# A change to a kernel

A Trainium2 kernel in raw Bass. Each change is traced through the code before it is run; then its result is given, and at the end why.

## The inputs

From the reference program:

~~~python
kernel_name = 'mk_adaln_d2_jaxref_r8_ef5b47'
~~~

The reference program's inputs, by name, type and shape:

~~~text
L0_attn_x: float32 [4, 512, 128]
L0_attn_W_q: float32 [128, 128]
L0_attn_W_dkv: float32 [128, 32]
L0_attn_W_uk: float32 [32, 128]
L0_attn_W_uv: float32 [32, 128]
L0_attn_W_o: float32 [128, 128]
L0_attn_ln_gamma: float32 [32]
L0_attn_ln_beta: float32 [32]
L0_ffn_Wr: float32 [128, 8]
L0_ffn_br: float32 [8]
L0_ffn_W1: float32 [8, 128, 256]
L0_ffn_b1: float32 [8, 256]
L0_ffn_W2: float32 [8, 256, 128]
L0_ffn_b2: float32 [8, 128]
L0_c: float32 [4, 128]
L0_wmod: float32 [128, 768]
L1_attn_w_attn: float32 [384, 128]
L1_attn_b_attn: float32 [384]
L1_attn_la_attn: float32 [32, 128]
L1_attn_lb_attn: float32 [384, 32]
L1_attn_w_proj: float32 [128, 128]
L1_attn_b_proj: float32 [128]
L1_attn_la_proj: float32 [32, 128]
L1_attn_lb_proj: float32 [128, 32]
L1_ffn_Wr: float32 [128, 8]
L1_ffn_W1: float32 [8, 128, 512]
L1_ffn_b1: float32 [8, 512]
L1_ffn_W2: float32 [8, 512, 128]
L1_ffn_b2: float32 [8, 128]
L1_c: float32 [4, 128]
L1_wmod: float32 [128, 768]
~~~

## The kernel

This version passes the check below. Parts that the changes do not touch are left out, as marked.

~~~python
from contextlib import ExitStack
import numpy as np
import concourse.bass as bass
from concourse import mybir
ALU = mybir.AluOpType
ACT = mybir.ActivationFunctionType
AX = mybir.AxisListType.X
F32 = mybir.dt.float32
BF16 = mybir.dt.bfloat16
U32 = mybir.dt.uint32
LAYERS = 2
B, T, C = 4, 512, 128
# ... lines 13 to 15 left out
NH, HD = 16, 8
GH = 4
NG = NH // GH
STEPS = B * NG
# ... lines 20 to 39 left out
def build(nc, a, out):
    with ExitStack() as ctx:
        def sb(name, shape, dt=F32):
            return ctx.enter_context(nc.sbuf_tensor(name, shape, dt))
        def sem(name):
            return ctx.enter_context(nc.semaphore(name))
# ... lines 46 to 48 left out
        hT = sb("hT", [P, B * T])
# ... lines 50 to 53 left out
        before = sb("before", [P, P], BF16)
# ... lines 55 to 60 left out
        cT = sb("cT", [P, LAYERS * B])
        silu = sb("silu", [P, 3, LAYERS * B])
        modT = sb("modT", [P, LAYERS, 6, B])
        gates = sb("gates", [P, LAYERS * B, 2, C])
# ... lines 65 to 69 left out
        wqkv = sb("wqkv", [P, 3 * C])
# ... lines 71 to 74 left out
        bqk = sb("bqk", [P, 2])
        bv = sb("bv", [P, C])
        bproj = sb("bproj", [1, C])
        wo = sb("wo", [P, LAYERS, C])
        wr = sb("wr", [P, LAYERS, NE])
# ... lines 80 to 82 left out
        b1 = [sb(f"b1_{L}", [P, NE, FC[L]]) for L in range(LAYERS)]
# ... lines 84 to 96 left out
        parts = sb("parts", [P, 2, 3, T], BF16)
# ... lines 98 to 106 left out
        rot = sb("rot", [P, 2, T])
        full = sb("full", [P, 2, T])
        gT = sb("gT", [NE, T])
        pw = sb("pw", [P, P_SLOTS, T])
        wmod = pw[:, 0:3, :].rearrange("p a (b n) -> p (a b n)", b=1).rearrange("p (l n) -> p l n", l=LAYERS)
# ... lines 112 to 150 left out
        scr_m = nc.dram_tensor("scr_m", (B, NG, 48, P), BF16, kind="Internal").ap()
        ld_x = [sem(f"ld_x{b}") for b in range(B)]
        ld_small, ld_mod, ld_attn, ld_moe = sem("ld_small"), sem("ld_mod"), sem("ld_attn"), sem("ld_moe")
        ld_latent = sem("ld_latent")
        ld_exp = [sem(f"ld_exp{k}") for k in range(W_SLOTS)]
        tails, pool_init = sem("tails"), sem("pool_init")
        act_silu, dve_silu, setup = sem("act_silu"), sem("dve_silu"), sem("setup")
        swapped, factors, updated = sem("swapped"), sem("factors"), sem("updated")
        pair_full = sem("pair_full")
        bank_full = sem("bank_full")
        ln_stat, ln_mv, ln_ve, ln_rstd = sem("ln_stat"), sem("ln_mv"), sem("ln_ve"), sem("ln_rstd")
# ... lines 162 to 168 stand in the diff
        m_out, m_in = [sem(f"m_out{g}") for g in range(NG)], [sem(f"m_in{g}") for g in range(NG)]
        weights, pv_done, pv_copied = sem("weights"), sem("pv_done"), sem("pv_copied")
        o_step, oT_ready, gated, x_done = sem("o_step"), sem("oT_ready"), sem("gated"), sem("x_done")
        logits_read, route_step, exp_in, exp_out = sem("logits_read"), sem("route_step"), sem("exp_in"), sem("exp_out")
        gate_ready, gT_ready, acc_step, hidden0 = sem("gate_ready"), sem("gT_ready"), sem("acc_step"), sem("hidden0")
        acc_started = sem("acc_started")
        chosen, pos_ready, gsplit, xsplit = sem("chosen"), sem("pos_ready"), sem("gsplit"), sem("xsplit")
        slots_ready, slotsT_ready = sem("slots_ready"), sem("slotsT_ready")
        buf_ready, slot_w_ready = sem("buf_ready"), sem("slot_w_ready")
        hidden1, yT_ready, y_turned, y_split = sem("hidden1"), sem("yT_ready"), sem("y_turned"), sem("y_split")
        summed, stored = sem("summed"), sem("stored")
# ... lines 180 to 184 left out
        n_mod = 16 * (2 + LAYERS)
        n_small = 16 * (len(SMALL) - 2)
        wq_in = a["L0_attn_W_q"]
        attn_loads = [
            (wq[:, 0, :], wq_in), (wuk[:, 0, :], a["L0_attn_W_uk"]), (wuv[:], a["L0_attn_W_uv"]),
            (wdkv[:], a["L0_attn_W_dkv"]), (lnlat[:], a["lnlat"]), (wqkv[:], a["w_attnT"]),
            (la_attn[:], a["L1_attn_la_attn"]), (lb_attn[:], a["lb_attnT"]), (la_proj[:], a["L1_attn_la_proj"]),
            (lb_proj[:], a["lb_projT"]), (bqk[:], a["bqk"]), (bv[:], a["bv"]), (bproj[:], a["bproj"]),
# ... lines 193 to 204 left out
        def _(sp):
            xv = a["L0_attn_x"].rearrange("b (i p) c -> b p i c", p=P)
            for n in SMALL[:2]:
                sp.dma_start(smalls[n][:], a[n]).then_inc(ld_mod, 16)
            for L in range(LAYERS):
                sp.dma_start(wmod[:, L, :], a[f"L{L}_wmod"]).then_inc(ld_mod, 16)
            for b in range(B):
                sp.dma_start(x[:, b * NI:(b + 1) * NI, :], xv[b]).then_inc(ld_x[b], 16)
            for dst, src in attn_loads[:5]:
                sp.dma_start(dst, src).then_inc(ld_latent, 16)
            for n in SMALL[2:]:
                sp.dma_start(smalls[n][:], a[n]).then_inc(ld_small, 16)
            for dst, src in attn_loads[5:]:
                sp.dma_start(dst, src).then_inc(ld_attn, 16)
            sp.wait_ge(ld_small, n_small)
            for b in range(B):
                for tile_, scr in ((tail_q, scr_q), (tail_k, scr_k)):
                    for h0 in (0, NH // 2):
                        sp.dma_start(scr[b, h0:h0 + NH // 2, MAX_ROW:HALF, :], tile_[:]).then_inc(tails, 16)
            sp.dma_start(w1_0, a["L0_ffn_W1"].rearrange("e p n -> p e n")).then_inc(ld_moe, 16)
            for e in range(NE):
                sp.dma_start(w2_0[:, e], a["L0_ffn_W2"][e].rearrange("(k p) n -> p k n", p=P)).then_inc(ld_moe, 16)
            def load_expert(e):
                k = e % W_SLOTS
                if e >= W_SLOTS:
                    sp.wait_ge(y_split, 5 * (e - W_SLOTS + 1))
                sp.dma_start(w1_1[:, k, :], a["L1_ffn_W1"][e]).then_inc(ld_exp[k], 16)
                sp.dma_start(w2_1[:, k], a["L1_ffn_W2"][e].rearrange("(k p) n -> p k n", p=P))\
# ... lines 233 to 239 stand in the diff
            def load_operands(L, b):
                sp.wait_ge(scr_done[0][b], 96 * (L + 1))
                sp.wait_ge(scr_done[1][b], 96 * (L + 1))
                for g in range(NG):
                    gs = L * STEPS + b * NG + g
                    if gs >= 2 * NG:
                        sp.wait_ge(pv_done, gs - 2 * NG + 1)
                    for par in range(2):
                        heads = slice(g * GH + par, (g + 1) * GH, 2)
                        rows = slice(par * HALF, (par + 1) * HALF)
                        sp.dma_start(qop[rows, b % 2, 2 * g:2 * g + 2, :],
                                     scr_q[b, heads].rearrange("h r t -> r h t")).then_inc(op_loaded[b % 2][g], 16)
                        sp.dma_start(kop[rows, b % 2, heads, :],
                                     scr_k[b, heads].rearrange("h r t -> r h t")).then_inc(op_loaded[b % 2][g], 16)
            for L in range(LAYERS):
                write_parts(L, 0)
                if L == 0:
                    sp.wait_ge(tails, 16 * 4 * B)
                    sp.wait_ge(pool_init, 4)
# ... lines 259 to 262 left out
                if L == 1:
                    sp.wait_ge(acc_step, B * NE * NI)
# ... lines 265 to 272 left out
            for b in range(B):
                sp.wait_ge(x_done, (2 * LAYERS - 1) * B + b + 1)
                sp.dma_start(ov[b], x[:, b * NI:(b + 1) * NI, :]).then_inc(stored, 16)
            sp.wait_ge(stored, 16 * B)
        @block.gpsimd
        def _(pool):
# ... lines 279 to 284 left out
            def stat(L, half, b):
                n = (2 * L + half) * B + b
                pool.wait_ge(ln_mv, NI * (n + 1))
                nc.gpsimd.tensor_scalar(ve[:, b, :], mv[:, b, :, 1], EPS, None, ALU.add).then_inc(ln_ve, 1)
                pool.wait_ge(ln_ve, n + 1)
                nc.gpsimd.tensor_tensor(rstd[:, b, :], ve[:, b, :], negh[:], ALU.pow).then_inc(ln_rstd, 1)
            def lat(b):
                pool.wait_ge(lat_mv, NI * (b + 1))
                nc.gpsimd.tensor_scalar(lve[:], lmv[:, :, 1], EPS, None, ALU.add).then_inc(lat_ve, 1)
                pool.wait_ge(lat_ve, b + 1)
                nc.gpsimd.tensor_tensor(lrstd[:], lve[:], negh[:], ALU.pow).then_inc(lat_rstd, 1)
            def max_turn(L, s):
                b, g = divmod(s, NG)
                gs = L * STEPS + s
# ... lines 299 to 301 left out
                src = scr_m[b, g].rearrange("(r part k) q -> r part k q", r=2, part=3)
                for par in range(2):
                    row = par * HALF + MAX_ROW
                    pool.dma_start(qop[row:row + 3, b % 2, 2 * g:2 * g + 2, :].rearrange("p j (i q) -> p (j i) q", i=NI),
                                   src[par]).then_inc(m_in[g], 16)
            work = dict(stat=stat, lat=lat, max_turn=max_turn)
# ... lines 308 to 311 left out
        def _(act):
            nb = [0]
            def next_bank():
                nb[0] += 1
                act.wait_ge(bank_full, nb[0])
                return bank[(nb[0] - 1) % 3]
            def modulation():
                act.wait_ge(ld_mod, n_mod)
                nc.scalar.activation(silu[:, 0, :], cT[:], ACT.Exp, scale=-1.0).then_inc(act_silu, 1)
            def turn(L, half, b):
                src = next_bank()
                act.wait_ge(setup, 2)
                nc.scalar.activation(hT[:, b * T:(b + 1) * T], src[:], ACT.Identity,
                                     scale=modT[:, L, 3 * half + 1, b:b + 1],
                                     bias=modT[:, L, 3 * half, b:b + 1]).then_inc(h_ready, 1)
            def lat_turn(b):
                src = next_bank()
# ... lines 329 to 334 stand in the diff
                if u == 0 and gs >= 2:
                    act.wait_ge(pv_done, gs - 1)
                nc.scalar.activation(pw[:, (s % 2) * ST_UNITS + u, :], src[:], ACT.Exp, scale=SCALE)\
                    .then_inc(weights, 1)
            def max_turn(L, s):
                src = next_bank()
                gs = L * STEPS + s
                if gs >= 2:
                    gp = gs - 2
                    act.wait_ge(m_out[gp % NG], 16 * (gp // NG + 1))
                nc.scalar.activation(mT[:, s % 2, :], src[0:48, :].bitcast(BF16)[:, 0:P], ACT.Copy)\
                    .then_inc(m_copied, 1)
            def out_turn(L, b):
                src = next_bank()
                nc.scalar.activation(oT[:], src[:], ACT.Copy).then_inc(oT_ready, 1)
            def weigh_copy(L, s):
                gs = L * STEPS + s
                act.wait_ge(pv_done, gs + 1)
                if gs == 0:
                    act.wait_ge(factors, 4 * LAYERS)
                if gs >= 2:
                    act.wait_ge(o_step, 2 * (gs - 1))
                nc.scalar.activation(oT4[:, gs % 2, :], pvb[:], ACT.Copy).then_inc(pv_copied, 1)
            def route_exp(L, b):
# ... lines 359 to 364 left out
            def hidden(n):
# ... lines 366 to 368 left out
                for f in range(FC[0]):
                    src = next_bank()
                    nc.scalar.activation(pw[:, (n % 3) * FC[0] + f, :], src[:], ACT.Relu,
                                         bias=b1[0][:, e, f:f + 1]).then_inc(hidden0, 1)
            def dispatch(b, k):
                src = next_bank()
                nc.scalar.activation(bufT[:, k * 4:(k + 1) * 4, b, :],
                                     src[:, 0:4 * CAPACITY].rearrange("p (e n) -> p e n", e=4), ACT.Identity,
                                     scale=modT[:, 1, 4, b:b + 1], bias=modT[:, 1, 3, b:b + 1])\
                    .then_inc(buf_ready, 1)
            def slots_turn(b, i):
                src = next_bank()
                nc.scalar.activation(slotsT[b][:, :, i * P:(i + 1) * P],
                                     src[0:CAPACITY, :].bitcast(BF16).rearrange("p (e n) -> p e n", e=NE),
                                     ACT.Copy).then_inc(slotsT_ready, 1)
            def expert_hidden(e):
                for f in range(FC[1]):
                    src = next_bank()
                    nc.scalar.activation(hid1[:, e % 2, f, :], src[:, 0:B * CAPACITY], ACT.Relu,
                                         bias=b1[1][:, e, f:f + 1]).then_inc(hidden1, 1)
            def expert_out(e):
                src = next_bank()
# ... lines 391 to 397 stand in the diff
                    work[name](*at)
        @block.tensor
        def _(pe):
            mm = nc.tensor.matmul
            np_, nb = [0], [0]
            pair_read, bank_read = [None, None], [None, None, None]
            def next_pair(*reader):
                n = np_[0] % 2
                np_[0] += 1
                if pair_read[n]:
                    pe.wait_ge(*pair_read[n])
                pair_read[n] = reader
                return pair[n]
            def next_bank(*reader):
                n = nb[0] % 3
                nb[0] += 1
                if bank_read[n]:
                    pe.wait_ge(*bank_read[n])
                bank_read[n] = reader
                return bank[n]
            def modulation():
                pe.wait_ge(ld_mod, n_mod)
                pe.wait_ge(dve_silu, 4)
                u = next_pair(setup, 1)
                for L in range(LAYERS):
                    for j in range(6):
                        last = mm(u[:, 0, L * 24 + j * B:L * 24 + (j + 1) * B], wmod[:, L, j * C:(j + 1) * C],
                                  silu[:, 2, L * B:(L + 1) * B], start=True, stop=True)
                last.then_inc(pair_full, 1)
            def gate_factors(L):
                u = next_pair(factors, 4 * L + 4)
                gw = wmod[:, L, :].rearrange("p (j k c) -> p k j c", j=2, k=3)[:, 2]
                for b in range(B):
                    last = mm(u[:, b // 2, (b % 2) * 256:(b % 2 + 1) * 256], silu_bc[:, L * B + b, :], gw,
                              start=True, stop=True)
                last.then_inc(pair_full, 1)
            def low_rank():
                pe.wait_ge(ld_attn, n_attn)
                u = next_pair(updated, 2)
                mm(u[:, 0, 0:3 * C], la_attn[:], lb_attn[:], start=True, stop=True)
                mm(u[:, 1, 0:C], la_proj[:], lb_proj[:], start=True, stop=True).then_inc(pair_full, 1)
            def turn(L, half, b):
# ... lines 440 to 442 left out
                dst = next_bank(h_ready, n + 1)
# ... lines 444 to 446 left out
                last.then_inc(bank_full, 1)
            def lat(b):
# ... lines 449 to 451 left out
                u = next_pair(lat_copied, b + 1)
                pe.wait_ge(h_ready, b + 1)
                for i in range(NI):
                    last = mm(u[:, 0, i * LAT:(i + 1) * LAT], hT[:, b * T + i * P:b * T + (i + 1) * P], wdkv[:],
                              start=True, stop=True)
                last.then_inc(pair_full, 1)
            def rotate_q(b):
                u = next_pair(rotated, 6 * b + 2)
                for v in range(2):
                    last = mm(u[:, v, :], wq[:, v, :], hT[:, b * T:(b + 1) * T], start=True, stop=True)
                last.then_inc(pair_full, 1)
            def lat_turn(b):
                dst = next_bank(latT_ready, b + 1)
                pe.wait_ge(latn_ready, NI * (b + 1))
                for i in range(NI):
                    last = nc.tensor.transpose(dst[0:LAT, i * P:(i + 1) * P], latn[:, i, :], ident[:])
                last.then_inc(bank_full, 1)
            def rotate_k(b):
                u = next_pair(rotated, 6 * b + 5)
                pe.wait_ge(latT_ready, b + 1)
                for v in range(2):
                    last = mm(u[:, v, :], wuk[:, v, :], latT[:], start=True, stop=True)
                last.then_inc(pair_full, 1)
# ... lines 475 to 486 stand in the diff
                    dst = u[:, 0, i * C:(i + 1) * C]
                    if L == 0:
                        last = mm(dst, latT[:, i * P:(i + 1) * P], wuv[:], start=True, stop=True)
                    else:
                        last = mm(dst, hT[:, b * T + i * P:b * T + (i + 1) * P], wqkv[:, 2 * C:3 * C],
                                  start=True, stop=True)
                last.then_inc(pair_full, 1)
            def scores_q(L, s, k):
                b, g = divmod(s, NG)
                if k == 0:
                    pe.wait_ge(op_loaded[b % 2][g], 64 * (L * 2 + b // 2 + 1))
                u = next_pair(reduced, 7 * (L * STEPS + s) + REDUCTIONS[k])
# ... lines 499 to 503 left out
                for h, v, i, c0 in jobs:
                    head = g * GH + h
                    n = (i + 1) * P
                    mm(u[:, v, c0:c0 + n], qop[:, b % 2, head // 2, i * P:(i + 1) * P],
                       kop[:, b % 2, head, 0:n], start=True, stop=False)
                    last = mm(u[:, v, c0 + i * P:c0 + n], identb[:], mask_q[:], start=False, stop=True)
                last.then_inc(pair_full, 1)
            def max_turn(L, s):
                dst = next_bank(m_copied, L * STEPS + s + 1)
                pe.wait_ge(msplit, 4 * (L * STEPS + s + 1))
                tb = dst[0:48, :].bitcast(BF16)[:, 0:P]
                nc.tensor.transpose(tb, mparts[:, s % 2].rearrange("p a b c -> p (a b c)"), identb[:])\
                    .then_inc(bank_full, 1)
            def scores_k(L, s, k):
                b, g = divmod(s, NG)
                if k == 0:
                    pe.wait_ge(m_in[g], 32 * (L * B + b + 1))
                dst = next_bank(weights, ST_UNITS * (L * STEPS + s) + k + 1)
                pr, k2 = divmod(k, 5)
                for hh, j, c0 in PAIR_UNITS[k2]:
                    head = g * GH + 2 * pr + hh
                    n = T - j * P
                    mm(dst[:, c0:c0 + n], kop[:, b % 2, head, j * P:(j + 1) * P],
                       qop[:, b % 2, head // 2, j * P:T], start=True, stop=False)
                    last = mm(dst[:, c0:c0 + P], identb[:], mask_k[:], start=False, stop=True)
                last.then_inc(bank_full, 1)
            def weigh(L, s):
                b, g = divmod(s, NG)
                gs = L * STEPS + s
                if g == 0:
                    pe.wait_ge(v_ready, NI * (L * B + b + 1))
# ... lines 535 to 542 left out
                for j in range(NI):
                    for h in range(GH):
                        slot, c0 = where[h, j]
                        col = (g * GH + h) * VW
                        last = mm(pvb[32 * h:32 * h + 32, j * P:T], vaug[:, b * NI + j, col:col + 32],
                                  pw[:, slot, c0:c0 + T - j * P], start=(j == 0), stop=(j == NI - 1))
                last.then_inc(pv_done, 1)
            def normalise(L, s):
                gs = L * STEPS + s
                u = next_pair(o_step, 2 * (gs + 1))
# ... lines 553 to 556 left out
                last.then_inc(pair_full, 1)
            def out_turn(L, b):
                dst = next_bank(oT_ready, L * B + b + 1)
                pe.wait_ge(o_step, 2 * (L * STEPS + (b + 1) * NG))
                for i in range(NI):
                    last = nc.tensor.transpose(dst[:, i * P:(i + 1) * P], o_nat[:, b % 2, i, :], ident[:])
                last.then_inc(bank_full, 1)
            def project(L, b):
                u = next_pair(gated, 2 * L * B + b + 1)
                pe.wait_ge(oT_ready, L * B + b + 1)
                for i in range(NI):
                    dst = u[:, 0, i * C:(i + 1) * C]
                    last = mm(dst, oT[:, i * P:(i + 1) * P], wo[:, L, :], start=True, stop=(L == 0))
                    if L == 1:
                        last = mm(dst, onesf[:], bproj[:], start=False, stop=True)
                last.then_inc(pair_full, 1)
            def logits(L, b):
                if L * B + b == 0:
                    pe.wait_ge(ld_attn, n_attn)
                u = next_pair(logits_read, L * B + b + 1)
                pe.wait_ge(h_ready, (2 * L + 1) * B + b + 1)
                for i in range(NI):
                    last = mm(u[:, 0, i * NE:(i + 1) * NE], hT[:, b * T + i * P:b * T + (i + 1) * P], wr[:, L, :],
                              start=True, stop=True)
                last.then_inc(pair_full, 1)
            def gate_turn(b):
                u = next_pair(gT_ready, b + 1)
# ... lines 584 to 586 left out
                last.then_inc(pair_full, 1)
            def acc_start(b):
                u = next_pair(acc_started, b + 1)
                pe.wait_ge(gT_ready, b + 1)
                for i in range(NI):
                    last = mm(u[:, 0, i * C:(i + 1) * C], gT[:, i * P:(i + 1) * P], b2_0[:], start=True, stop=True)
                last.then_inc(pair_full, 1)
            def position(b):
                u = next_pair(pos_ready, b + 1)
                pe.wait_ge(chosen, 2 * (b + 1))
                for i in range(NI):
                    dst = u[:, 0, i * NE:(i + 1) * NE]
                    last = mm(dst, before[:], sel[:, b * NI + i, :], start=True, stop=(i == 0))
                    for k in range(i):
                        last = mm(dst, ones[:], sel[:, b * NI + k, :], start=False, stop=(k == i - 1))
                last.then_inc(pair_full, 1)
            def hidden(n):
# ... lines 604 to 606 left out
                for f in range(FC[0]):
                    dst = next_bank(hidden0, FC[0] * n + f + 1)
                    mm(dst[:], w1_0[:, e, f * P:(f + 1) * P], hT[:, b * T:(b + 1) * T],
                       start=True, stop=True).then_inc(bank_full, 1)
            def outputs(n):
                b, e = divmod(n, NE)
                u = next_pair(acc_step, NI * (n + 1))
                pe.wait_ge(hidden0, FC[0] * (n + 1))
                for i in range(NI):
                    for f in range(FC[0]):
                        last = mm(u[:, 0, i * C:(i + 1) * C], pw[:, (n % 3) * FC[0] + f, i * P:(i + 1) * P],
                                  w2_0[:, e, f, :], start=(f == 0), stop=(f == FC[0] - 1))
                last.then_inc(pair_full, 1)
            def dispatch(b, k):
# ... lines 621 to 628 left out
                last.then_inc(bank_full, 1)
            def slots_turn(b, i):
# ... lines 631 to 634 left out
                last.then_inc(bank_full, 1)
            def slot_weights(b):
# ... lines 637 to 642 left out
                last.then_inc(pair_full, 1)
            def expert_hidden(e):
# ... lines 645 to 647 left out
                for f in range(FC[1]):
                    dst = next_bank(hidden1, FC[1] * e + f + 1)
                    mm(dst[:, 0:B * CAPACITY], w1_1[:, e % W_SLOTS, f * P:(f + 1) * P],
                       bufT[:, e].rearrange("p b n -> p (b n)"), start=True, stop=True).then_inc(bank_full, 1)
            def expert_out(e):
                dst = next_bank(yT_ready, e + 1)
                pe.wait_ge(hidden1, FC[1] * (e + 1))
                for f in range(FC[1]):
                    last = mm(dst[:, 0:B * CAPACITY], w2_1[:, e % W_SLOTS, f, :], hid1[:, e % 2, f, :],
                              start=(f == 0), stop=(f == FC[1] - 1))
                last.then_inc(bank_full, 1)
            def expert_turn(e):
                if e == 0:
                    pe.wait_ge(pv_copied, LAYERS * STEPS)
# ... lines 662 to 668 left out
            def combine(e):
# ... lines 670 to 674 left out
                for b in range(B):
                    for i in range(NI):
                        for part in range(3):
                            last = mm(pair[b // 2][:, b % 2, i * C:(i + 1) * C], slotsT[b][:, e, i * P:(i + 1) * P],
                                      parts[0:CAPACITY, e % 2, part, b * C:(b + 1) * C],
# ... lines 680 to 683 left out
            work = dict(modulation=modulation, gate_factors=gate_factors, low_rank=low_rank, turn=turn, lat=lat,
                        rotate_q=rotate_q, lat_turn=lat_turn, rotate_k=rotate_k, bias_qk=bias_qk, values=values,
                        scores_q=scores_q, max_turn=max_turn, scores_k=scores_k, weigh=weigh, normalise=normalise,
                        out_turn=out_turn, project=project, logits=logits, gate_turn=gate_turn,
                        acc_start=acc_start, position=position, hidden=hidden, outputs=outputs,
                        dispatch=dispatch, slots_turn=slots_turn, slot_weights=slot_weights,
# ... lines 690 to 694 left out
        def _(v):
            V = nc.vector
            npair = [0]
            def next_pair():
                n = npair[0]
                npair[0] += 1
                v.wait_ge(pair_full, n + 1)
                return pair[n % 2]
            def tiles_of(b):
                return slice(b * NI, (b + 1) * NI)
            def modulation():
                v.wait_ge(act_silu, 1)
                V.tensor_scalar(silu[:, 1, :], silu[:, 0, :], 1.0, None, ALU.add).then_inc(dve_silu, 1)
# ... lines 708 to 712 left out
                V.tensor_copy(silu_bc[:], silu[:, 2, :].unsqueeze(2).to_broadcast([P, LAYERS * B, P]))\
                    .then_inc(dve_silu, 1)
                u = next_pair()
                V.tensor_copy(modT[:], u[:, 0, 0:48].rearrange("p (l j b) -> p l j b", l=LAYERS, j=6))\
                    .then_inc(setup, 1)
                v.wait_ge(setup, 1)
                V.tensor_scalar(modT[:, :, 1::3, :], modT[:, :, 1::3, :], 1.0, None, ALU.add).then_inc(setup, 1)
# ... lines 720 to 725 left out
            def gate_factors(L):
                u = next_pair()
# ... lines 728 to 732 left out
                V.scalar_tensor_tensor(out=gabs, in0=gsign, scalar=-1.0, in1=uv,
                                       op0=ALU.add, op1=ALU.mult).then_inc(factors, 1)
# ... lines 735 to 737 left out
                V.scalar_tensor_tensor(out=gates[:, L * B:(L + 1) * B], in0=gsign, scalar=-1.0,
                                       in1=gabs, op0=ALU.add, op1=ALU.mult).then_inc(factors, 1)
            def low_rank():
                u = next_pair()
                v.wait_ge(ld_attn, n_attn)
                V.scalar_tensor_tensor(out=wqkv[:], in0=u[:, 0, 0:3 * C], scalar=0.5, in1=wqkv[:],
                                       op0=ALU.mult, op1=ALU.add).then_inc(updated, 1)
                V.scalar_tensor_tensor(out=wo[:, 1, :], in0=u[:, 1, 0:C], scalar=0.5, in1=wo[:, 1, :],
                                       op0=ALU.mult, op1=ALU.add).then_inc(updated, 1)
# ... lines 747 to 758 left out
            def norm(L, half, b):
# ... lines 760 to 762 left out
                for i in range(NI):
                    t = b * NI + i
                    V.tensor_scalar(xn[:, t, :], x[:, t, :], mv[:, b, i, 0:1], rstd[:, b, i:i + 1],
                                    ALU.subtract, ALU.mult).then_inc(ln_xn, 1)
            def lat(b):
                u = next_pair()
# ... lines 769 to 774 left out
                    V.bn_stats(lstats[:, i, :], latc[:, i, :]).then_inc(lat_stat, 1)
                for i in range(NI):
                    v.wait_ge(lat_stat, NI * b + i + 1)
                    V.bn_aggr(lmv[:, i, :], lstats[:, i, :]).then_inc(lat_mv, 1)
            def lat_norm(b):
                v.wait_ge(lat_mv, NI * (b + 1))
                v.wait_ge(lat_rstd, b + 1)
                if b:
                    v.wait_ge(latT_ready, b)
# ... lines 784 to 825 stand in the diff
                    v.wait_ge(pool_init, 5)
                dst = vaug[:, tiles_of(b), 0:NH * VW].rearrange("p i (h k) -> p i h k", k=VW)[:, :, :, 0:HD]
                src = u[:, 0, :].rearrange("p (i h k) -> p i h k", i=NI, h=NH)
                for i in range(NI):
                    if L == 0:
                        V.tensor_copy(dst[:, i], src[:, i]).then_inc(v_ready, 1)
                    else:
                        V.tensor_tensor(dst[:, i], src[:, i], bv[:].rearrange("p (h k) -> p h k", k=HD), ALU.add)\
                            .then_inc(v_ready, 1)
            def scores_q(L, s, k):
                u = next_pair()
                gs = L * STEPS + s
# ... lines 838 to 852 left out
            def split_max(gs):
                v.wait_ge(reduced, 7 * (gs + 1))
                src, dst = negmax[:, gs % 2].rearrange("p r j i -> p r (j i)"), mparts[:, gs % 2]
                V.tensor_copy(dst[:, :, 0, :], src).then_inc(msplit, 1)
                v.wait_ge(msplit, 4 * gs + 1)
                V.tensor_tensor(mres[:], src, dst[:, :, 0, :], ALU.subtract).then_inc(msplit, 1)
# ... lines 859 to 861 left out
                V.tensor_tensor(dst[:, :, 2, :], mres[:], dst[:, :, 1, :], ALU.subtract).then_inc(msplit, 1)
            def normalise(L, s):
                gs = L * STEPS + s
                b, g = divmod(s, NG)
                u = next_pair()
# ... lines 867 to 874 left out
            def residual(src, L, half, b):
                n = (2 * L + half) * B + b + 1
                gb = gates[:, L * B + b, half, :].unsqueeze(1).to_broadcast([P, NI, C])
                if n == 1:
                    v.wait_ge(factors, 4 * LAYERS)
                else:
                    v.wait_ge(x_done, n - 1)
                V.tensor_tensor(upd[:], src, gb, ALU.mult).then_inc(gated, 1)
                v.wait_ge(gated, n)
                xb = x[:, tiles_of(b), :]
                V.tensor_tensor(xb, xb, upd[:], ALU.add).then_inc(x_done, 1)
            def project(L, b):
                residual(next_pair()[:, 0, :].rearrange("p (i c) -> p i c", i=NI), L, 0, b)
            def logits(L, b):
                ts = tiles_of(b)
                u = next_pair()
                lgp = u[:, 0, 0:NI * NE].rearrange("p (t e) -> p t e", e=NE)
                if L == 0:
                    if b == 0:
                        v.wait_ge(ld_attn, n_attn)
                    V.tensor_tensor(lg[:, ts, :], lgp, br[:].unsqueeze(1).to_broadcast([P, NI, NE]), ALU.add)\
# ... lines 896 to 898 left out
                    V.tensor_tensor(wk[:, 0, ts], top[:, ts, 1], top[:, ts, 0], ALU.subtract).then_inc(exp_in, 1)
                else:
# ... lines 901 to 903 left out
                    V.tensor_tensor(lgs[:, ts, :], lg[:, ts, :], bc(wk[:, 0, ts]), ALU.subtract)\
# ... lines 905 to 922 left out
            def route(L, b):
                ts = tiles_of(b)
                v.wait_ge(exp_out, L * B + b + 1)
                if L == 0:
                    r(V.tensor_scalar(wk[:, 0, ts], wk[:, 1, ts], 1.0, None, ALU.add))
# ... lines 928 to 930 left out
                else:
                    r(V.tensor_reduce(wk[:, 1, ts], ex[:, ts, :], AX, ALU.add))
# ... lines 933 to 939 left out
                if L == 1:
                    V.tensor_tensor(sel[:, ts], oh[:, 0, ts], oh[:, 1, ts], ALU.add).then_inc(chosen, 1)
                    v.wait_ge(chosen, 2 * b + 1)
                    V.tensor_scalar(away[:, ts], sel[:, ts], -FAR, FAR, ALU.mult, ALU.add).then_inc(chosen, 1)
                for k in range(2):
                    r(V.tensor_tensor(oh[:, k, ts], oh[:, k, ts], bc(wts[k]), ALU.mult))
                V.tensor_tensor(gate[:, ts], oh[:, 0, ts], oh[:, 1, ts], ALU.add).then_inc(gate_ready, 1)
            def gate_turn(b):
                u = next_pair()
# ... lines 949 to 951 left out
            def acc_start(b):
                u = next_pair()
                V.tensor_copy(acc[:, tiles_of(b), :], u[:, 0, :].rearrange("p (t c) -> p t c", t=NI))\
                    .then_inc(acc_started, 1)
            def position(b):
                u = next_pair()
                v.wait_ge(chosen, 2 * (b + 1))
                V.tensor_tensor(pos[:, tiles_of(b)], u[:, 0, 0:NI * NE].rearrange("p (t e) -> p t e", e=NE),
                                away[:, tiles_of(b)], ALU.add).then_inc(pos_ready, 1)
            def outputs(n):
                b, e = divmod(n, NE)
                u = next_pair()
# ... lines 964 to 966 left out
                for i in range(NI):
# ... lines 968 to 970 left out
                    V.scalar_tensor_tensor(out=acc[:, t, :], in0=u[:, 0, i * C:(i + 1) * C],
                                           scalar=gate[:, t, e:e + 1], in1=acc[:, t, :],
                                           op0=ALU.mult, op1=ALU.add).then_inc(acc_step, 1)
# ... lines 974 to 976 left out
            def split_gates(b):
# ... lines 978 to 982 left out
                v.wait_ge(gsplit, 4 * b + 1)
                V.tensor_tensor(gres[:], gate[:, ts], gparts[:, ts, :, 0], ALU.subtract).then_inc(gsplit, 1)
                v.wait_ge(gsplit, 4 * b + 2)
                V.tensor_copy(gparts[:, ts, :, 1], gres[:]).then_inc(gsplit, 1)
                v.wait_ge(gsplit, 4 * b + 3)
                V.tensor_tensor(gparts[:, ts, :, 2], gres[:], gparts[:, ts, :, 1], ALU.subtract)\
                    .then_inc(gsplit, 1)
            def split_rows(b):
# ... lines 991 to 997 stand in the diff
                src = xn[:, tiles_of(b), :].rearrange("p i c -> p (i c)")
                dst, res = parts[:, b % 2], rot[:, b % 2, :]
                V.tensor_copy(dst[:, 0, :], src).then_inc(xsplit, 1)
                v.wait_ge(xsplit, 4 * b + 1)
                V.tensor_tensor(res, src, dst[:, 0, :], ALU.subtract).then_inc(xsplit, 1)
                v.wait_ge(xsplit, 4 * b + 2)
                V.tensor_copy(dst[:, 1, :], res).then_inc(xsplit, 1)
                v.wait_ge(xsplit, 4 * b + 3)
                V.tensor_tensor(dst[:, 2, :], res, dst[:, 1, :], ALU.subtract).then_inc(xsplit, 1)
            def fill_slots(b):
                v.wait_ge(pos_ready, b + 1)
                if b == 0:
                    v.wait_ge(pv_done, LAYERS * STEPS)
# ... lines 1011 to 1016 left out
            def slot_weights(b):
                u = next_pair()
                V.tensor_reduce(slot_w[0:CAPACITY, :, b], u[0:CAPACITY, 0, 0:3 * NE].rearrange("p (e k) -> p e k", e=NE),
                                AX, ALU.add).then_inc(slot_w_ready, 1)
            def expert_turn(e):
# ... lines 1022 to 1027 left out
                y, res, dst = full[0:CAPACITY, 0, :], rot[0:CAPACITY, 0, :], parts[0:CAPACITY, e % 2]
# ... lines 1029 to 1033 left out
                V.tensor_copy(dst[:, 0, :], y).then_inc(y_split, 1)
                v.wait_ge(y_split, 5 * e + 2)
                V.tensor_tensor(res, y, dst[:, 0, :], ALU.subtract).then_inc(y_split, 1)
                v.wait_ge(y_split, 5 * e + 3)
                V.tensor_copy(dst[:, 1, :], res).then_inc(y_split, 1)
                v.wait_ge(y_split, 5 * e + 4)
                V.tensor_tensor(dst[:, 2, :], res, dst[:, 1, :], ALU.subtract).then_inc(y_split, 1)
            def finish(b):
                v.wait_ge(summed, b + 1)
# ... lines 1043 to 1049 stand in the diff
                        fill_slots=fill_slots, slot_weights=slot_weights, expert_turn=expert_turn, finish=finish)
            for name, *at in ORDER:
                if name in work:
                    work[name](*at)
def with_extras(base, extras):
    out, k = [], 0
    for n, stage in enumerate(base):
        out.append(stage)
        upto = len(extras) * (n + 1) // len(base)
        out += extras[k:upto]
        k = upto
# ... lines 1061 to 1070 stand in the diff
def attention_step(L, s, extras):
    base = []
    later = {0: 0, 2: 1, 4: 2, 6: 3, 8: 4}
    for u in range(ST_UNITS):
# ... lines 1075 to 1081 stand in the diff
        if s and u == 4:
            base.append(("weigh_copy", L, s - 1))
        if s and u == 7:
            base.append(("normalise", L, s - 1))
    return with_extras(base, extras)
def first_scores(L):
    out = []
    for s in range(NG):
        out += [("scores_q", L, s, k) for k in range(5)]
        if s:
            out.append(("max_turn", L, s - 1))
    return out
def attention_stages(L, more):
    out = []
    pending = []
    for s in range(STEPS):
        extras = list(more.get(s, []))
        b, r = divmod(s, NG)
        if b:
            done = routing_stages(L, b - 1)
            extras += {0: [], 1: [("out_turn", L, b - 1)], 2: [("project", L, b - 1)] + done[:1],
                       3: done[1:4]}[r]
        if r == 0 and b > 1:
            extras = routing_stages(L, b - 2)[4:] + extras
        out += attention_step(L, s, extras)
    return out
def tail_stages(L):
    last = routing_stages(L, B - 1)
    return ([("weigh", L, STEPS - 1), ("weigh_copy", L, STEPS - 1)],
            routing_stages(L, B - 2)[4:] + [("normalise", L, STEPS - 1), ("out_turn", L, B - 1),
                                            ("project", L, B - 1)] + last)
def order():
    out = [("modulation",)]
    n = [norm_stages(0, 0, b) for b in range(B)]
# ... lines 1116 to 1123 stand in the diff
    for b in range(B):
        for e in range(NE):
            nth = b * NE + e
            if nth == 0:
                groups.append([("hidden", 0)])
            groups.append(([("hidden", nth + 1)] if nth + 1 < B * NE else []) + [("outputs", nth)])
    flat = groups[0]
    g = groups[1:]
    later = [[("gate_residual", b)] + norm_stages(1, 0, b) + input_stages(1, b) for b in range(B)]
    flat += sum(with_extras(g[0:NE], [[t] for t in tail]), [])
    flat += sum(with_extras(g[NE:2 * NE], [[t] for t in later[0]]), [])
    first = first_scores(1)
    cut = len(first) // 2
# ... lines 1137 to 1143 stand in the diff
               [("slots_turn", b, i) for i in range(NI)] + [("slot_weights", b)]
    out += with_extras(now + dispatch(0) + dispatch(1), tail[:-len(routing_stages(1, B - 1)) + 3])
    out += with_extras(dispatch(2), tail[-len(routing_stages(1, B - 1)) + 3:])
    out += dispatch(3)
    out += [("expert_hidden", 0), ("expert_out", 0), ("expert_hidden", 1)]
    for e in range(NE):
        out.append(("expert_turn", e))
        if e + 1 < NE:
            out.append(("expert_out", e + 1))
# ... lines 1153 to 1157 left out
def kernel(**inputs):
# ... lines 1159 to 1173 left out
    arrays["bqk"] = ins["L1_attn_b_attn"][:2 * C].reshape(2, C).T
# ... lines 1175 to 1177 left out
    for L in range(LAYERS):
# ... lines 1179 to 1205 left out
~~~

## The check

Each version is built for the chip and then run in the instruction-level simulator with its race detector on. The run must end, and the outputs must be finite and agree with the reference within bounds. A version can fail by a data race, a semaphore race, a deadlock, NaN or inf, wrong values, a read of memory that it has not written, or a refusal by the build. The simulator fills memory that was never written with NaN and refuses most reads of bytes that still belong to an earlier tile. The race detector takes semaphore waits and drains, with what follows from them, as order. Queue order serves between TensorE's matmuls and transposes, except in the row-tile case below; on another engine it does not order a compute instruction's write after an earlier compute instruction's read, whatever the distance. It also counts as data races, when nothing orders them, two engines on one PSUM bank and 32-partition quadrant, reads included; two matmuls from different row tiles of one tiling mode into one bank and quadrant; and two Pool instructions in which different Q7 cores both read or both write the same 16 partitions, the cores being counted from each operand's start partition. A wait on an engine's compute instruction covers its earlier compute instructions. Most reads of SBUF or PSUM bytes last written under another tensor's name are refused, padding included.

## Change 1, to the kernel above

~~~diff
--- before.py
+++ after.py
@@ -162,7 +162,7 @@
         lat_stat, lat_mv, lat_ve, lat_rstd = sem("lat_stat"), sem("lat_mv"), sem("lat_ve"), sem("lat_rstd")
         lat_copied = sem("lat_copied")
         ln_xn, h_ready, latn_ready, latT_ready = sem("ln_xn"), sem("h_ready"), sem("latn_ready"), sem("latT_ready")
-        rotated, biased, split, v_ready = sem("rotated"), sem("biased"), sem("split"), sem("v_ready")
+        rotated, biased, split, v_ready = sem("rotated"), sem("biased"), [sem(f"split_{n}") for n in "qk"], sem("v_ready")
         scr_done = [[sem(f"scr_{n}{b}") for b in range(B)] for n in "qk"]
         op_loaded = [[sem(f"op_loaded{i}_{g}") for g in range(NG)] for i in range(2)]
         reduced, msplit, m_copied = sem("reduced"), sem("msplit"), sem("m_copied")
@@ -233,7 +233,7 @@
                   .then_inc(ld_exp[k], 16)
             def write_parts(L, b):
                 for n, (scr, order_) in enumerate(((scr_q, Q_PARTS), (scr_k, K_PARTS))):
-                    sp.wait_ge(split, 8 * (L * B + b) + 4 * (n + 1))
+                    sp.wait_ge(split[n], 4 * (L * B + b + 1))
                     for r, part in enumerate(order_):
                         sp.dma_start(scr[b, :, r * HD:(r + 1) * HD, :], parts[:, n, part, :])\
                           .then_inc(scr_done[n][b], 16)
@@ -329,6 +329,27 @@
                 act.wait_ge(ld_latent, n_latent)
                 nc.scalar.activation(latT[:], src[0:LAT, :], ACT.Identity, scale=lnlat[:, 0:1],
                                      bias=lnlat[:, 1:2]).then_inc(latT_ready, 1)
+            def bias_qk(b):
+                for n in range(2):
+                    src = next_bank()
+                    act.wait_ge(split[n], 4 * (B + b))
+                    nc.scalar.activation(full[:, n, :], src[:], ACT.Identity, bias=bqk[:, n:n + 1])\
+                        .then_inc(biased, 1)
+            def split_part(L, b, n, k):
+                if k % 2:
+                    return
+                base = 4 * (L * B + b)
+                if k == 0:
+                    if L == 0:
+                        act.wait_ge(rotated, 6 * b + 3 * n + 3)
+                    else:
+                        act.wait_ge(biased, 2 * b + n + 1)
+                    if L * B + b:
+                        act.wait_ge(scr_done[n][(b - 1) % B], 96 * (L + (b > 0)))
+                    nc.scalar.activation(parts[:, n, 0, :], full[:, n, :], ACT.Copy).then_inc(split[n], 1)
+                else:
+                    act.wait_ge(split[n], base + 2)
+                    nc.scalar.activation(parts[:, n, 1, :], rot[:, n, :], ACT.Copy).then_inc(split[n], 1)
             def scores_k(L, s, u):
                 src = next_bank()
                 gs = L * STEPS + s
@@ -391,7 +412,7 @@
                 nc.scalar.activation(oT4[:, e % 2, 0:B * CAPACITY], src[:, 0:B * CAPACITY], ACT.Identity,
                                      bias=b2_1[:, e:e + 1]).then_inc(yT_ready, 1)
             work = dict(modulation=modulation, turn=turn, lat_turn=lat_turn, scores_k=scores_k,
-                        max_turn=max_turn, out_turn=out_turn, weigh_copy=weigh_copy, route_exp=route_exp, hidden=hidden, dispatch=dispatch,
+                        bias_qk=bias_qk, split_part=split_part, max_turn=max_turn, out_turn=out_turn, weigh_copy=weigh_copy, route_exp=route_exp, hidden=hidden, dispatch=dispatch,
                         slots_turn=slots_turn, expert_hidden=expert_hidden, expert_out=expert_out)
             for name, *at in ORDER:
                 if name in work:
@@ -475,12 +496,11 @@
             def bias_qk(b):
                 if b == 0:
                     pe.wait_ge(updated, 2)
-                u = next_pair(biased, 2 * (b + 1))
                 pe.wait_ge(h_ready, 2 * B + b + 1)
                 for v in range(2):
-                    last = mm(u[:, v, :], wqkv[:, v * C:(v + 1) * C], hT[:, b * T:(b + 1) * T],
-                              start=True, stop=True)
-                last.then_inc(pair_full, 1)
+                    dst = next_bank(biased, 2 * b + v + 1)
+                    mm(dst[:], wqkv[:, v * C:(v + 1) * C], hT[:, b * T:(b + 1) * T],
+                       start=True, stop=True).then_inc(bank_full, 1)
             def values(L, b):
                 u = next_pair(v_ready, NI * (L * B + b + 1))
                 for i in range(NI):
@@ -784,42 +804,31 @@
                 for i in range(NI):
                     V.tensor_scalar(latn[:, i, :], latc[:, i, :], lmv[:, i, 0:1], lrstd[:, i:i + 1],
                                     ALU.subtract, ALU.mult).then_inc(latn_ready, 1)
-            def split_parts(L, b, n):
-                base = 8 * (L * B + b) + 4 * n
-                if L * B + b:
-                    pb = (b - 1) % B
-                    v.wait_ge(scr_done[n][pb], 96 * (L + (b > 0)))
-                src = full[:, n, :]
-                V.tensor_copy(parts[:, n, 0, :], src).then_inc(split, 1)
-                v.wait_ge(split, base + 1)
-                V.tensor_tensor(rot[:, n, :], src, parts[:, n, 0, :], ALU.subtract).then_inc(split, 1)
-                v.wait_ge(split, base + 2)
-                V.tensor_copy(parts[:, n, 1, :], rot[:, n, :]).then_inc(split, 1)
-                v.wait_ge(split, base + 3)
-                V.tensor_tensor(parts[:, n, 2, :], rot[:, n, :], parts[:, n, 1, :], ALU.subtract).then_inc(split, 1)
+            def split_part(L, b, n, k):
+                if k % 2 == 0:
+                    return
+                base = 4 * (L * B + b)
+                v.wait_ge(split[n], base + k)
+                if k == 1:
+                    V.tensor_tensor(rot[:, n, :], full[:, n, :], parts[:, n, 0, :], ALU.subtract).then_inc(split[n], 1)
+                else:
+                    V.tensor_tensor(parts[:, n, 2, :], rot[:, n, :], parts[:, n, 1, :], ALU.subtract)\
+                        .then_inc(split[n], 1)
             def rotate(b, n):
                 u = next_pair()
                 done = 6 * b + 3 * n
                 if b or n:
-                    v.wait_ge(split, 8 * b + 4 * n)
+                    v.wait_ge(split[0], 4 * (b + n))
+                if b:
+                    v.wait_ge(split[1], 4 * b)
                 V.tensor_tensor(rot[:, 0, :], u[:, 0, :], cosT[:], ALU.mult).then_inc(rotated, 1)
                 V.tensor_tensor(rot[:, 1, :], u[:, 1, :], sinT[:], ALU.mult).then_inc(rotated, 1)
                 v.wait_ge(rotated, done + 2)
                 V.tensor_tensor(full[:, n, :], rot[:, 0, :], rot[:, 1, :], ALU.add).then_inc(rotated, 1)
-                v.wait_ge(rotated, done + 3)
-                split_parts(0, b, n)
             def rotate_q(b):
                 rotate(b, 0)
             def rotate_k(b):
                 rotate(b, 1)
-            def bias_qk(b):
-                u = next_pair()
-                v.wait_ge(split, 8 * (B + b))
-                for n in range(2):
-                    V.tensor_scalar(full[:, n, :], u[:, n, :], bqk[:, n:n + 1], None, ALU.add).then_inc(biased, 1)
-                for n in range(2):
-                    v.wait_ge(biased, 2 * b + n + 1)
-                    split_parts(1, b, n)
             def values(L, b):
                 u = next_pair()
                 if L * B + b == 0:
@@ -991,7 +1000,7 @@
                 v.wait_ge(ln_xn, NI * (3 * B + b + 1))
                 if b < 2:
                     v.wait_ge(scr_done[b][B - 1], 96 * LAYERS)
-                    v.wait_ge(split, 8 * LAYERS * B)
+                    v.wait_ge(split[b], 4 * LAYERS * B)
                 else:
                     v.wait_ge(buf_ready, 2 * (b - 1))
                     v.wait_ge(xsplit, 4 * (b - 1))
@@ -1043,7 +1052,7 @@
                 residual(pair[b // 2][:, b % 2, :].rearrange("p (i c) -> p i c", i=NI), 1, 1, b)
             work = dict(modulation=modulation, swap_halves=swap_halves, gate_factors=gate_factors,
                         low_rank=low_rank, stat=stat, norm=norm, lat=lat, rotate_q=rotate_q, lat_norm=lat_norm,
-                        rotate_k=rotate_k, bias_qk=bias_qk, values=values, scores_q=scores_q, normalise=normalise,
+                        rotate_k=rotate_k, split_part=split_part, values=values, scores_q=scores_q, normalise=normalise,
                         project=project, logits=logits, route=route,
                         gate_turn=gate_turn, acc_start=acc_start, position=position, outputs=outputs,
                         gate_residual=gate_residual, split_gates=split_gates, split_rows=split_rows,
@@ -1061,10 +1070,14 @@
     return out
 def norm_stages(L, half, b):
     return [("stat", L, half, b), ("norm", L, half, b), ("turn", L, half, b)]
+def split_stages(L, b, n):
+    return [("split_part", L, b, n, k) for k in range(4)]
 def input_stages(L, b):
     if L == 0:
-        return [("lat", b), ("rotate_q", b), ("lat_norm", b), ("lat_turn", b), ("rotate_k", b), ("values", L, b)]
-    return [("bias_qk", b), ("values", L, b)]
+        return [("lat", b), ("rotate_q", b), ("lat_norm", b)] + split_stages(L, b, 0) + \
+               [("lat_turn", b), ("rotate_k", b)] + split_stages(L, b, 1) + [("values", L, b)]
+    queries, keys = split_stages(L, b, 0), split_stages(L, b, 1)
+    return [("bias_qk", b)] + [stage for two in zip(queries, keys) for stage in two] + [("values", L, b)]
 def routing_stages(L, b):
     out = norm_stages(L, 1, b) + [("logits", L, b), ("route_exp", L, b), ("route", L, b)]
     return out + ([("gate_turn", b), ("acc_start", b)] if L == 0 else [("position", b)])
@@ -1075,7 +1088,7 @@
         base.append(("scores_k", L, s, u))
         if u in later and s + NG < STEPS:
             base.append(("scores_q", L, s + NG, later[u]))
-        if u == 1 and s + NG - 1 < STEPS:
+        if u == 3 and s + NG - 1 < STEPS:
             base.append(("max_turn", L, s + NG - 1))
         if s and u == 3:
             base.append(("weigh", L, s - 1))
@@ -1116,8 +1129,8 @@
     out += n[0][:1] + n[1][:1] + n[0][1:] + [("swap_halves",)] + input_stages(0, 0) + n[1][1:] + n[2][:1] + input_stages(0, 1)
     out += with_extras(first_scores(0), n[3][:1] + n[2][1:] + n[3][1:] +
                         [("gate_factors", 0), ("gate_factors", 1), ("low_rank",)])
-    out += attention_stages(0, {0: input_stages(0, 2)[:3], 1: input_stages(0, 2)[3:],
-                                4: input_stages(0, 3)[:3], 5: input_stages(0, 3)[3:]})
+    out += attention_stages(0, {0: input_stages(0, 2)[:7], 1: input_stages(0, 2)[7:],
+                                4: input_stages(0, 3)[:7], 5: input_stages(0, 3)[7:]})
     now, tail = tail_stages(0)
     out += now
     groups = []
@@ -1137,7 +1150,7 @@
     flat += sum(with_extras(g[2 * NE:3 * NE], [[t] for t in later[1] + first[:cut]]), [])
     flat += sum(with_extras(g[3 * NE:], [[t] for t in later[2] + first[cut:]]), [])
     out += flat
-    out += attention_stages(1, {0: later[3][:3], 1: later[3][3:5], 2: later[3][5:]})
+    out += attention_stages(1, {0: later[3][:5], 1: later[3][5:10], 2: later[3][10:]})
     now, tail = tail_stages(1)
     def dispatch(b):
         return [("split_gates", b), ("split_rows", b), ("fill_slots", b), ("dispatch", b, 0), ("dispatch", b, 1)] + \
~~~

### Trace

1. Hunks in order.
 - Semaphores: `split` becomes two, `split_q` and `split_k`.
 - SP `write_parts`: waits `split[n]` at `4 * (L * B + b + 1)`.
 - ACT: gains `bias_qk` (two banks, writes `full[:, n, :]`) and `split_part` for k = 0, 2 (writes `parts[:, n, 0]`, `parts[:, n, 1]`); its work dict is extended.
 - PE `bias_qk`: takes two `next_bank` instead of one `next_pair`.
 - DVE: `split_parts` and `bias_qk` go; `split_part` for k = 1, 3 stays there; `rotate` has new waits.
 - DVE `split_rows`: waits `split[b]`.
 - Order: `split_stages`, new `input_stages`, `max_turn` moved from u = 1 to u = 3, slices `[:7]`, `[7:]`, `[:5]`, `[5:10]`, `[10:]`.

2. The counter, run by hand for n = 0. At L = 0, b = 0, base = 0: ACT writes part 0 (1), DVE waits 1 and writes `rot` (2), ACT waits 2 and writes part 1 (3), DVE waits 3 and writes part 2 (4). SP waits 4. At L = 1, b = 1, base = 20: 21, 22, 23, 24, with SP at 4·6 = 24. The last, L = 1, b = 3, ends at 32; `split_rows` waits 4·2·4 = 32. Two engines increment one semaphore: can an increment arrive early? Step base+1 of the next batch follows `act.wait_ge(scr_done[n][(b - 1) % B], ...)`, whose DMAs waited for the previous multiple of 4. Every increment is chained to the one before it, so no wait has two candidates.

3. `scr_done` values. L = 0, b = 1: `scr_done[n][0]` at 96·1. L = 1, b = 0: `scr_done[n][3]` at 96·1. L = 1, b = 3: `scr_done[n][2]` at 192. Six DMAs of 16 make 96 per write, so each matches. Does DVE's write of part 2 need its own wait? It follows base+3, which follows the ACT instruction issued after the `scr_done` wait; the order carries over.

4. `rotate`'s removed `v.wait_ge(rotated, done + 3)`. DVE now reads `full[:, n]` at k = 1 after base+1, and ACT reached that after `rotated` 6b+3n+3. For b = 0, n = 1 that is 6, the third increment of the second rotate. The read after write is covered.

5. `rot` and `full` being overwritten. `rotate(b, 0)` waits `split[0]` at 4b and `split[1]` at 4b; `rotate(b, 1)` waits `split[0]` at 4(b+1) and `split[1]` at 4b. For b = 0, n = 1: `split[0]` ≥ 4, so ACT's k = 2 read and DVE's k = 3 read of `rot[:, 0]` are finished, and `rot[:, 1]` has only its earlier rotate reader, before that split. For b = 2, n = 0: 8 and 8, so both halves of batch 1 are finished.

6. The layer seam. `rotate(3, 1)` adds from `rot[:, 0]`; at L = 1, b = 0 DVE writes `rot[:, 0]` after `split[0]` ≥ 17. Is that write ordered after that read on the same engine? `split[0]` reached 16 before `rotate(3, 1)`, so the bias wait alone gives nothing. However ACT passed `act.wait_ge(rotated, 6 * b + 3 * n + 3)` = 24 in `split_part(0, 3, 1, 0)` earlier in its stream, and only then issued the instruction that makes 17. The chain through ACT orders it.

7. ACT `bias_qk`: `act.wait_ge(split[n], 4 * (B + b))` is 16, 20, 24, 28; every reader of `full[:, n]` for the preceding batch is counted in it. The following read by ACT has its own wait, `biased` 2b+n+1, needed because ACT's own queue would not order it. `bqk` arrives under `ld_attn`, and ACT prints no such wait. PE's `low_rank` has `pe.wait_ge(ld_attn, n_attn)` ahead of its `bias_qk`, and ACT reads after `bank_full` from there, so the load is ordered by that route.

8. PSUM. The result is `[P, T]` fp32, T = 512, 2 KiB: one bank, as the Trainium skill's PSUM page allows. PE and ACT each take two banks per `bias_qk` at the same place in `ORDER`, so the modulo-3 counts agree. PE records `(biased, 2 * b + v + 1)` as reader: b = 0 gives 1, 2; b = 3 gives 7, 8. PE and DVE both lose one `next_pair`, so those also agree; four removals keep the parity for later stages. `combine` names `pair` directly; its waits, lines 670 to 674, are left out.

9. Operand legality: ACT reads PSUM and SBUF and writes SBUF; `Copy` from fp32 to bf16 and `Identity` with a `[128,1]` bias fit the ScalarE page. The residual is taken against the actual bf16 part, so the three-part sum remains accurate.

10. Deadlock. `input_stages(0, b)` has 3+4+2+4+1 = 14 stages; `[:7]` ends after the query split, before `rotate_k`, which needs it. `later[3]` has 1+3+10 = 14; `[:5]` ends with `bias_qk`, `[5:10]` holds five split stages, `[10:]` the last three and `values`. `with_extras` keeps order. ACT's stage 0 waits on SP, and SP may be held by `pv_done` or `acc_step`. The old DVE wait stood in `rotate` or `bias_qk`; the new one stands in `split_part`, behind that stage in `ORDER`. SP's lines 259 to 262 are unprinted, but no new wait on SP is added. Is batch 3 of layer 1 ready in time? Its scores begin at step 8, its splits end in step 2.

11. `max_turn` at u = 3, step s, serves step s+3; `scores_k` for that step comes three steps later, and waits `m_in`. PE's `msplit` wait is only met sooner. PE, ACT and Pool take the same order. The hidden part of `scores_q` decides where `split_max` runs; for the last step it must be within `scores_q(15, ·)`, already before.

12. `split_rows(b)` for b = 0, 1 waits on `split[b]` = 32 and `scr_done[b][3]`, exactly the half of `parts` and `rot` it writes. `expert_turn` later writes `full[:, 0]` and `rot[:, 0]`: DVE has passed `split[0]` = 32. It also writes `parts` half 1, after `split_rows(1)`'s wait.

13. Weighing: no fault came out of the printed lines. The riskiest access is DVE's write of `rot[:, 0]` at the layer seam, closed by ACT's `rotated` wait of 24. What remains is unprinted scratch use of `rot`, `full` or `split`. The forecast is that the version passes.

Verdict before the run: it passes the check (chance of passing: 87 in 100).

### Result

The version passed the check.

## Why change 1 passed

A near version failed with a data race:

~~~text
RaceCondition: Single-core race (core 0)
READ(rot) without proper synchronization with prior op WRITE(rot) which is DVE instruction #591, but this READ is only synchronized with DVE instructions through #582.
Prior Instruction I-8506 : DVE TensorTensor wait:S[split]>=33 out=[dt.float32@rot_set:[[1024, 128], [1, 512]]] in=[dt.float32@full_set:[[1024, 128], [1, 512]], dt.bfloat16@parts_set:[[3072, 128], [1, 512]]] op=AluOpType.subtract  update:S[split]++1
Current Instruction I-1277 : ACT Activation wait:S[split]>=34 out=[dt.bfloat16@parts_set+512:[[3072, 128], [1, 512]]] in=[dt.float32@rot_set:[[1024, 128], [1, 512]], 0, 1, 0] func=ActivationFunctionType.Copy  update:S[split]++1
~~~

From that version to this one (the hunks that bear on the fault; 3 others are left out):

~~~diff
--- before.py
+++ after.py
@@ -163,5 +163,5 @@
         lat_copied = sem("lat_copied")
         ln_xn, h_ready, latn_ready, latT_ready = sem("ln_xn"), sem("h_ready"), sem("latn_ready"), sem("latT_ready")
-        rotated, biased, split, v_ready = sem("rotated"), sem("biased"), sem("split"), sem("v_ready")
+        rotated, biased, split, v_ready = sem("rotated"), sem("biased"), [sem(f"split_{n}") for n in "qk"], sem("v_ready")
         scr_done = [[sem(f"scr_{n}{b}") for b in range(B)] for n in "qk"]
         op_loaded = [[sem(f"op_loaded{i}_{g}") for g in range(NG)] for i in range(2)]
@@ -339,5 +339,5 @@
                 if k % 2:
                     return
-                base = 8 * (L * B + b) + 4 * n
+                base = 4 * (L * B + b)
                 if k == 0:
                     if L == 0:
@@ -347,8 +347,8 @@
                     if L * B + b:
                         act.wait_ge(scr_done[n][(b - 1) % B], 96 * (L + (b > 0)))
-                    nc.scalar.activation(parts[:, n, 0, :], full[:, n, :], ACT.Copy).then_inc(split, 1)
+                    nc.scalar.activation(parts[:, n, 0, :], full[:, n, :], ACT.Copy).then_inc(split[n], 1)
                 else:
-                    act.wait_ge(split, base + 2)
-                    nc.scalar.activation(parts[:, n, 1, :], rot[:, n, :], ACT.Copy).then_inc(split, 1)
+                    act.wait_ge(split[n], base + 2)
+                    nc.scalar.activation(parts[:, n, 1, :], rot[:, n, :], ACT.Copy).then_inc(split[n], 1)
             def scores_k(L, s, u):
                 src = next_bank()
@@ -808,16 +808,18 @@
                 if k % 2 == 0:
                     return
-                base = 8 * (L * B + b) + 4 * n
-                v.wait_ge(split, base + k)
+                base = 4 * (L * B + b)
+                v.wait_ge(split[n], base + k)
                 if k == 1:
-                    V.tensor_tensor(rot[:, n, :], full[:, n, :], parts[:, n, 0, :], ALU.subtract).then_inc(split, 1)
+                    V.tensor_tensor(rot[:, n, :], full[:, n, :], parts[:, n, 0, :], ALU.subtract).then_inc(split[n], 1)
                 else:
                     V.tensor_tensor(parts[:, n, 2, :], rot[:, n, :], parts[:, n, 1, :], ALU.subtract)\
-                        .then_inc(split, 1)
+                        .then_inc(split[n], 1)
             def rotate(b, n):
                 u = next_pair()
                 done = 6 * b + 3 * n
                 if b or n:
-                    v.wait_ge(split, 8 * b + 4 * n)
+                    v.wait_ge(split[0], 4 * (b + n))
+                if b:
+                    v.wait_ge(split[1], 4 * b)
                 V.tensor_tensor(rot[:, 0, :], u[:, 0, :], cosT[:], ALU.mult).then_inc(rotated, 1)
                 V.tensor_tensor(rot[:, 1, :], u[:, 1, :], sinT[:], ALU.mult).then_inc(rotated, 1)
~~~

The weakest spot is layer 1, where `zip(queries, keys)` interleaves the two split chains, so ACT issues query part 0, then key part 0, before it reaches query part 1. In the passing version each chain counts on its own semaphore: ACT's `act.wait_ge(split[n], base + 2)` can be met only by ACT's `parts[:, n, 0, :]` increment followed by DVE's subtraction into `rot[:, n, :]`, which itself waits `base + k` with k = 1.

The near version used one `split` with `base = 8 * (L * B + b) + 4 * n`. For queries at L = 1, b = 0 the base is 32, so DVE waits 33 and ACT waits 34, as in the message. The key part 0 copy carries no `split` wait: it waits on `biased` and `scr_done`, then increments. ACT's own two copies therefore lift `split` from 32 to 34, and the Activation I-1277 can read `rot` while DVE's I-8506 has not written it. The message names that pair and says the read is ordered with DVE only through #582, against #591. That key part 0 supplied the 34 is read from the code.

The rule is in the code: a threshold proves a particular increment only if no other increment can supply the count.

The trace in hindsight. Step 2 decided it: it asked whether a wait has two candidates and showed that each increment on `split[n]` follows the one before. Step 13 ranked the layer seam of `rot[:, 0]` as riskiest; the near run puts the risk at ACT's part 1 read in the interleaved layer 1 chains, which step 2's counter closes. The interleaving itself was never set against that counter.

Steps 8, 10 and 11 rested partly on left-out lines (`combine`'s waits, SP's order, where `split_max` runs), and step 3's "Six DMAs" on part lists not printed. Step 10 argued from DVE's old wait places, which does not cover ACT as a newly blocked engine. The pass settles these for the simulator; a chip is not run.

To carry over. When a serial chain is split across two engines and two such chains are interleaved, check that no wait on a shared counter can be met by the other chain's increment; a semaphore per chain, with every increment following the last, closes this.
